# A change to a kernel

A Trainium2 kernel in raw Bass. Each change is traced through the code before it is run; then its result is given, and at the end why.

## The inputs

From the reference program:

~~~python
kernel_name = 'mk_adj_ffn_d1_adj_r2_1f863c'
_drawn_inputs = setup_inputs
def setup_inputs(seed: int=0):
    np.random.seed(seed)
    _w = jnp.asarray
    def _rec_inputs():
        import jax
        import jax.numpy as jnp
        _gk = jax.random.key(seed)
        x = -0.0002928 + 1 * jax.random.normal(jax.random.fold_in(_gk, 1), (32, 256, 256), jnp.float32)
        _a = jax.random.bernoulli(jax.random.fold_in(_gk, 2), 0.0625, (256, 256))
        adj = _a.astype(jnp.int32)
        return (x, adj)
    x, adj = _rec_inputs()
    def _L0_gnn_setup():
        import jax, jax.numpy as jnp
        import numpy as np
        D_MODEL = 256
        NUM_HEADS = 8
        D_HEAD = D_MODEL // NUM_HEADS
        B, N = (4, 1024)
        key = jax.random.key(seed)
        ks = jax.random.split(key, 10)
        s = 1.0 / np.sqrt(D_MODEL)
        inp = {'h': jax.random.normal(ks[0], (B, N, D_MODEL), dtype=jnp.float32), 'adj': jax.random.randint(ks[1], (N, N), 0, 2, dtype=jnp.int32), 'Wq': jax.random.uniform(ks[2], (D_MODEL, D_MODEL), jnp.float32, -s, s), 'bq': jax.random.uniform(ks[3], (D_MODEL,), jnp.float32, -s, s), 'Wk': jax.random.uniform(ks[4], (D_MODEL, D_MODEL), jnp.float32, -s, s), 'bk': jax.random.uniform(ks[5], (D_MODEL,), jnp.float32, -s, s), 'Wv': jax.random.uniform(ks[6], (D_MODEL, D_MODEL), jnp.float32, -s, s), 'bv': jax.random.uniform(ks[7], (D_MODEL,), jnp.float32, -s, s), 'Wo': jax.random.uniform(ks[8], (D_MODEL, D_MODEL), jnp.float32, -s, s), 'bo': jax.random.uniform(ks[9], (D_MODEL,), jnp.float32, -s, s)}
        return inp
    _L0_gnn_all = _L0_gnn_setup()
    _L0_gnn_in = {k: v for k, v in _L0_gnn_all.items() if k in ('Wq', 'bq', 'Wk', 'bk', 'Wv', 'bv', 'Wo', 'bo')}
    del _L0_gnn_all
    def _L0_ffn_setup():
        import jax, jax.numpy as jnp
        import numpy as np
        NEXPERTS = 16
        key = jax.random.key(seed)
        k1, k2, k3, k4 = jax.random.split(key, 4)
        B, S, D = (4, 1024, 256)
        E, Sets, F = (16, 4, 32)
        scale = 0.02
        return {'x': jax.random.normal(k1, (B, S, D), dtype=jnp.float32), 'controller': jax.random.normal(k2, (D, E, Sets), dtype=jnp.float32) * scale, 'f1': jax.random.normal(k3, (D, E, Sets, F), dtype=jnp.float32) * scale, 'f2': jax.random.normal(k4, (E, Sets, F, D), dtype=jnp.float32) * scale}
    _L0_ffn_all = _L0_ffn_setup()
    _L0_ffn_in = {k: v for k, v in _L0_ffn_all.items() if k in ('controller', 'f1', 'f2')}
    del _L0_ffn_all
    return {'x': x, 'adj': adj, 'L0_gnn_Wq': _L0_gnn_in['Wq'], 'L0_gnn_bq': _L0_gnn_in['bq'], 'L0_gnn_Wk': _L0_gnn_in['Wk'], 'L0_gnn_bk': _L0_gnn_in['bk'], 'L0_gnn_Wv': _L0_gnn_in['Wv'], 'L0_gnn_bv': _L0_gnn_in['bv'], 'L0_gnn_Wo': _L0_gnn_in['Wo'], 'L0_gnn_bo': _L0_gnn_in['bo'], 'L0_ffn_controller': _L0_ffn_in['controller'], 'L0_ffn_f1': _L0_ffn_in['f1'], 'L0_ffn_f2': _L0_ffn_in['f2']}
def setup_inputs(seed=0):
    import zlib
    import numpy as np
    out = dict(_drawn_inputs(seed))
    spreads = {}
    factors = {'L0_gnn_bq': 28.886, 'L0_gnn_bk': 64.0, 'L0_gnn_bv': 2.804}
    for name, (base, spread) in spreads.items():
        noise = np.random.default_rng([zlib.crc32(name.encode()), seed]).standard_normal(out[name].shape)
        drawn = base * np.exp(spread * noise) if base else spread * noise
        out[name] = jnp.asarray(drawn.astype(out[name].dtype))
    for name, factor in factors.items():
        out[name] = (out[name] * factor).astype(out[name].dtype)
    return out
~~~

## The kernel

This version passes the check below. Parts that the changes do not touch are left out, as marked.

~~~python
from contextlib import ExitStack
import numpy as np
import concourse.bass as bass
from concourse import mybir
F32 = mybir.dt.float32
F32R = mybir.dt.float32r
BF16 = mybir.dt.bfloat16
I32 = mybir.dt.int32
ALU = mybir.AluOpType
ACT = mybir.ActivationFunctionType
AX = mybir.AxisListType
# ... lines 12 to 18 stand in the diff
    DH = D // HEADS
    KT = D // P
    QT = N // P
    G = HEADS * DH // P
    HPG = P // DH
    PAIRS = HEADS // 2
    SCALE = float(1.0 / np.sqrt(DH))
    TILES = B * N // P
# ... lines 27 to 32 left out
    GPT = P // T
    CG = CT * GPT
# ... lines 35 to 39 left out
    assert D == 2 * P and N == 2 * P and DH == 32 and ES == 64 and F == 32 and CG == P and B % 4 == 0
    scratch = nc.dram_tensor("scratch", (CHUNKS * CG, ES * D), F32, kind="Internal").ap()
    def by_group(c, q):
        rows = slice(c * CG, c * CG + CG) if isinstance(c, int) else bass.ds(c * CG, CG)
        return scratch[rows, 4 * q * D:4 * (q + 1) * D]
    def by_expert(c, tile):
        first = c * CG + GPT * tile
        rows = slice(first, first + GPT) if isinstance(c, int) else bass.ds(first, GPT)
# ... lines 48 to 50 left out
    with ExitStack() as ctx:
        def sb(name, shape, dt=F32):
            return ctx.enter_context(nc.sbuf_tensor(name, shape, dt))
        def sem(name):
            return ctx.enter_context(nc.semaphore(name))
        X1 = sb("X1", [P, TILES, D])
        f1s = sb("f1s", [P, KT, ES, F])
        f2s = sb("f2s", [P, QUADS, D])
# ... lines 59 to 75 stand in the diff
        nanv = sb("nanv", [P, 2, QT])
        floor = (nc.sbuf_base + 31) // 32 * 32
        at = [floor]
        def place(name, shape, dt=F32):
            v = nc.alloc_sbuf_tensor_at(name, shape, dt, offset=at[0])
            at[0] += int(np.prod(shape[1:])) * (2 if dt == BF16 else 4)
            return v
        parts = place("parts", [P, 4, G, N], F32R)
        stack = place("stack", [P, 2, HPG, 2, G * N], F32R)
        PTs = place("PTs", [P, HEADS, QT * N])
        Ps = place("Ps", [P, 2, QT, 2, N])
        WT = place("WT", [P, 4, KT, D])
        Vs = place("Vs", [P, 2, QT, D])
        hT = place("hT", [P, KT, N])
        rexp = place("rexp", [P, QT, D])
        rbc = place("rbc", [P, G, N])
# ... lines 92 to 98 stand in the diff
        adjs = PTs[:, 4, :].bitcast(I32).rearrange("p (t k) -> p t k", t=QT)
        adjf = PTs[:, 5, :].rearrange("p (t k) -> p t k", t=QT)
        at[0] = floor
        XS = place("XS", [P, KT, ES, CG])
        h2 = place("h2", [P, 2, UT, D])
        h2T = place("h2T", [P, KT, UT * P])
        LT = h2T[:, 0, :]
        permT = place("permT", [P, CT * P])
        inner = h2T[:, :, :].rearrange("p k (b g) -> p (k b) g", g=CG)
        stage = place("stage", [P, SLOTS, 4, D])
        XRlast = nc.alloc_sbuf_tensor_at("XRlast", [P, CT, 4, D], F32, offset=floor)
        XR = stage
        assert at[0] >= attention_end
        one = place("one", [P, 2, UT * P])
        permBD = place("permBD", [P, 2, 2, 4, P])
        assert at[0] <= nc.sbuf_usable_end
        banks = ctx.enter_context(nc.psum_tensor("bank", [P, 8, 512], F32))
        bank = [banks[:, i, :] for i in range(8)]
        S = bank[0:3]
        PTb = bank[4:6]
        Ob = bank[6]
        M = (bank[7], bank[3])
        w_in = sem("w_in")
        ffn_in = sem("ffn_in")
        x_in = [sem("x_in0"), sem("x_in1")]
        consts = sem("consts")
        zeroed = sem("zeroed")
        setup_dve = sem("setup_dve")
        wt_ready = sem("wt_ready")
        wt_saved = sem("wt_saved")
        dve_chain = sem("dve_chain")
        act_chain = sem("act_chain")
# ... lines 131 to 133 left out
        root_done = sem("root_done")
# ... lines 135 to 141 left out
        s_ready = sem("s_ready")
        max_done = sem("max_done")
        exp_done = sem("exp_done")
        pt_ready = sem("pt_ready")
        pt_dve = sem("pt_dve")
        pt_act = sem("pt_act")
# ... lines 148 to 171 left out
        def in_loop(n):
            return not isinstance(n, int)
        def batches(eng, body):
            body(0, 0, False)
            body(1, 1, False)
            with eng.Fori(1, B // 2 - 1) as i:
                for par in range(2):
                    body(i * 2 + par, par, False)
            body(B - 2, 0, False)
            body(B - 1, 1, True)
        def xbatch(v, b):
            return v[:, b * QT:b * QT + QT, :] if isinstance(b, int) else v[:, bass.ds(b * QT, QT), :]
        def xtile(i):
# ... lines 185 to 190 stand in the diff
            src = bank[4 + (8 * u + m) % 3][:, :].rearrange("p (g e) -> p g e", e=ES)
            return copy(XS[:, k, :, GPT * tile:GPT * tile + GPT].rearrange("p e g -> p g e"), src)
        def one_hot_block(half, j):
            r = slice(32 * j, 32 * j + 32)
            return (permBD[r, half, :, j, :],
                    bank[3][r, half * 2 * P:(half + 1) * 2 * P].rearrange("p (t e) -> p t e", t=2))
        def out_bank(s):
            return bank[(7, 0, 1, 2)[s % 4]]
# ... lines 199 to 208 left out
        def _(sp):
# ... lines 210 to 212 left out
            def load_x(b, par):
                if in_loop(b) or (b - par) * 8 > 0:
                    sp.wait_ge(x_in[par], (b - par) * 8)
                sp.dma_start(xbatch(X1, b), xbatch(xt, b)).then_inc(x_in[par], 16)
            def stack_parts(b, par):
                sp.wait_ge(q_saved, b + 1)
                sp.wait_ge(k_saved, b + 1)
                for j in range(HPG):
                    src = parts[32 * j:32 * j + 32, :, :, :].rearrange("p s g n -> p s (g n)")
                    for r, chosen in enumerate((slice(0, 3, 2), slice(0, 4, 3), slice(1, 3, 1), slice(1, 4, 2))):
                        sp.dma_start(stack[32 * r:32 * r + 32, par, j, :, :].bitcast(F32), src[:, chosen, :].bitcast(F32))\
# ... lines 224 to 228 left out
            with sp.Fori(1, B // 2 - 1) as i:
# ... lines 230 to 236 left out
            for half in range(2):
                sp.dma_start(ctl[:, :, half, :], controller.rearrange("(t p) e s -> p t (e s)", p=P)).then_inc(ffn_in, 16)
# ... lines 239 to 246 left out
            def gather(c, tile):
# ... lines 248 to 250 left out
                else:
                    if in_loop(c) or c * (CT // 2) + tile // 2 > 0:
                        sp.wait_ge(sc_ready, c * (CT // 2) + tile // 2)
                sp.dma_start(XR[:, tile % 2, :, :], by_expert(c, tile)).then_inc(gathered[tile % 2], 16)
            def store(c, s):
                n = c * (CT // 2) + s
                sp.wait_ge(fin_done, n + 1)
                tiles = slice(2 * n, 2 * n + 2) if isinstance(n, int) else bass.ds(n * 2, 2)
                sp.dma_start(ot[:, tiles, :], X1[:, tiles, :]).then_inc(out_done, 16)
# ... lines 260 to 275 left out
                             scratch[rows, :].rearrange("(c two) (e d) -> (two e) c d", two=2, d=D))\
                    .then_inc(last_in[i], 16)
            for s in range(CT // 2):
                store(CHUNKS - 1, s)
            sp.wait_ge(out_done, CHUNKS * (CT // 2) * 16)
# ... lines 281 to 291 stand in the diff
            for t in range(T):
                nc.gpsimd.memset(tie[:, 0, t:t + 1], float(values[t])).then_inc(zeroed, 1)
            pool.wait_ge(bias_done, 1)
            def add_bo(b, par, last):
                pool.wait_ge(ln_done, b + 1)
                xb = xbatch(X1, b)
                nc.gpsimd.tensor_tensor(xb, xb, bob[:, :, :], ALU.add).then_inc(bo_added, 1)
            batches(pool, add_bo)
            def keep(c, u):
                n = c * UNITS + u
                pool.wait_ge(perm_done, n + 1)
                if in_loop(c) or (c - 1) * (CT // 2) + 2 * u + 2 > 0:
                    pool.wait_ge(sc_ready, (c - 1) * (CT // 2) + 2 * u + 2)
                nc.gpsimd.tensor_tensor(permT[:, u * UT * P:(u + 1) * UT * P], one[:, u % 2, :], one[:, u % 2, :],
                                        ALU.mult).then_inc(kept, 1)
            for u in range(UNITS):
                keep(0, u)
            with pool.Fori(1, CHUNKS) as c:
                for u in range(UNITS):
# ... lines 311 to 317 stand in the diff
                    for ib in range(KT):
                        last = nc.tensor.transpose(bank[k][:, ib * D + ob * P:ib * D + ob * P + P],
# ... lines 320 to 326 stand in the diff
            pe.wait_ge(bias_done, 1)
            def h_transpose(b):
                pe.wait_ge(ln_done, b + 1)
                if in_loop(b) or b > 0:
                    pe.wait_ge(v_saved, b)
                for t in range(QT):
                    for k in range(KT):
                        last = nc.tensor.transpose(M[0][:, k * N + t * P:k * N + t * P + P],
                                                   hn[:, t, k * P:k * P + P], ident[:, :])
                last.then_inc(hT_ready, 1)
            def project(w, m, ready):
                for g in range(G):
                    for k in range(KT):
                        last = nc.tensor.matmul(m[:, g * N:g * N + N], WT[:, w, k, g * P:g * P + P], hT[:, k, :],
                                                start=(k == 0), stop=(k == KT - 1))
                last.then_inc(ready, 1)
            def q_project(b):
                pe.wait_ge(hT_saved, b + 1)
                if isinstance(b, int) and b < 3:
                    if in_loop(b) or b > 0:
                        pe.wait_ge(q_saved, b)
                else:
                    if in_loop(b) or b - 2 > 0:
                        pe.wait_ge(res_done, b - 2)
                project(0, M[1], q_ready)
            def k_project(b):
                pe.wait_ge(hT_saved, b + 1)
                project(1, M[0], k_ready)
            def v_project(b):
                pe.wait_ge(k_saved, b + 1)
                for t in range(QT):
                    for k in range(KT):
# ... lines 359 to 389 stand in the diff
                if g == 0:
                    if in_loop(b) or b > 0:
                        pe.wait_ge(onorm_done, b)
                    pe.wait_ge(v_saved, b + 1)
                for k in range(QT):
                    for j in range(HPG):
                        h = g * HPG + j
                        last = nc.tensor.matmul(Ob[32 * j:32 * j + 32, g * N:g * N + N],
                                                Vs[:, par, k, h * DH:h * DH + DH], PTs[:, h, k * N:k * N + N],
                                                start=(k == 0), stop=(k == QT - 1))
                last.then_inc(pv_ready, 1)
            def r_transpose(b, last):
# ... lines 402 to 404 left out
                else:
                    if in_loop(b) or b > 0:
                        pe.wait_ge(res_done, b)
                for g in range(G):
                    for t in range(QT):
                        last = nc.tensor.transpose(M[1][:, g * N + t * P:g * N + t * P + P],
                                                   rexp[:, t, g * P:g * P + P], ident[:, :])
                last.then_inc(rbc_ready, 1)
            def o_project(b):
                pe.wait_ge(onorm_done, b + 1)
                pe.wait_ge(rbc_saved, b + 1)
                for t in range(QT):
                    for g in range(G):
                        last = nc.tensor.matmul(M[1][:, t * D:t * D + D], OT[:, g, t * P:t * P + P], WT[:, 3, g, :],
                                                start=(g == 0), stop=(g == G - 1))
# ... lines 420 to 422 left out
            k_project(0)
            v_project(0)
            h_transpose(1)
            def batch(b, par, last):
                first = isinstance(b, int) and b == 0
                late = isinstance(b, int) and b >= B - 2
# ... lines 429 to 455 stand in the diff
            pe.wait_ge(ffn_in, 16 * 4)
            pe.wait_ge(zeroed, 2 + T)
            pe.wait_ge(res_done, B)
            def unit_transpose(n, par):
                pe.wait_ge(h2_done, n + 1)
                for k in range(KT):
                    for t in range(UT):
                        last = nc.tensor.transpose(bank[k][:, t * P:t * P + P],
                                                   h2[:, par, t, k * P:k * P + P], ident[:, :])
                last.then_inc(h2T_ready, 1)
            def logits(n):
                pe.wait_ge(h2T_saved, n + 1)
                if in_loop(n) or n > 0:
                    pe.wait_ge(perm_done, n)
                for k in range(KT):
                    last = nc.tensor.matmul(bank[2][:, :], ctl[:, k, :, :], h2T[:, k, :],
                                            start=(k == 0), stop=(k == KT - 1))
                last.then_inc(log_ready, 1)
            def one_hot_transpose(n, par):
                pe.wait_ge(perm_done, n + 1)
                if in_loop(n) or 2 * n > 0:
                    pe.wait_ge(pbd_dve, 2 * n)
                if in_loop(n) or 2 * n > 0:
                    pe.wait_ge(pbd_act, 2 * n)
                for t in range(UT):
                    last = nc.tensor.transpose(bank[3][:, t * P:t * P + P],
                                               one[:, par, t * P:t * P + P], ident[:, :])
                last.then_inc(pbt_ready, 1)
            def select(c, u, t):
                n = c * UNITS + u
                half = t // 2
                pe.wait_ge(pbd_dve, 2 * n + half + 1)
                pe.wait_ge(pbd_act, 2 * n + half + 1)
                for k in range(KT):
# ... lines 490 to 493 left out
                    elif m == 0:
                        if in_loop(c) or c * QUADS > 0:
                            pe.wait_ge(st_dve, c * QUADS)
                        if in_loop(c) or c * QUADS > 0:
                            pe.wait_ge(st_act, c * QUADS)
                    nc.tensor.matmul(bank[4 + m % 3][:, :], h2[:, u % 2, t, k * P:k * P + P],
                                     permBD[:, half, t % 2, :, :], start=True, stop=True).then_inc(sel_ready, 1)
            def expand(c, q):
                if q > 1:
                    per, before = relu_half(q - 2)
                    pe.wait_ge((in_act, in_dve)[q % 2], c * per + before + 1)
# ... lines 505 to 510 left out
            def contract(c, q):
                n = c * QUADS + q
                per, before = relu_half(q)
                pe.wait_ge((in_act, in_dve)[q % 2], c * per + before + 1)
# ... lines 515 to 528 left out
            def scatter_last(s):
# ... lines 530 to 535 left out
                for tt in range(2):
                    for j in range(4):
                        pr = (2 * s + tt) * 4 + j
# ... lines 539 to 542 left out
            def scatter(c, s):
# ... lines 544 to 548 left out
                for tt in range(2):
                    pe.wait_ge(gathered[tt], (n + 1) * 16)
                    for j in range(4):
                        pr = (2 * s + tt) * 4 + j
# ... lines 553 to 594 left out
                scatter_last(s)
        @block.scalar
        def _(act):
            for t, b in ((bqs, bq), (bks, bk), (bvs, bv)):
# ... lines 599 to 619 stand in the diff
                nc.scalar.copy(Vs[:, par, :, :], M[0][:, :].rearrange("p (t d) -> p t d", t=QT)).then_inc(v_saved, 1)
            def save_high(b, par, which, ready, bias, done):
                act.wait_ge(ready, b + 1)
                if which == 0:
                    for h in range(2):
                        if in_loop(b) or stacked_before(b, par) > 0:
                            act.wait_ge(stacked[1 - par][h], stacked_before(b, par))
                for g in range(G):
                    last = nc.scalar.activation(parts[:, 2 * which, g, :], M[1 - which][:, g * N:g * N + N], ACT.Identity,
                                                bias=bias[:, g:g + 1])
                last.then_inc(done, 1)
            def stacked_before(b, par):
                return 128 * ((b + 1) // 2) if isinstance(b, int) else (b + par) * 64
            def save_q(b, par):
# ... lines 634 to 656 stand in the diff
                    act.wait_ge(pv_ready, 2 * b + h // 4 - 1)
                nc.scalar.copy(PTs[:, h, :], PTb[h % 2][:, :]).then_inc(pt_act, 1)
# ... lines 659 to 694 stand in the diff
            def save_h2T(n):
                act.wait_ge(h2T_ready, n + 1)
                if in_loop(n) or n > 0:
                    act.wait_ge(perm_done, n)
                for k in range(KT):
                    last = nc.scalar.copy(h2T[:, k, :], bank[k][:, :])
                last.then_inc(h2T_saved, 1)
            def save_one_hot(n, half):
                act.wait_ge(pbt_ready, n + 1)
                if in_loop(n) or n * 8 - 4 + 4 * half > 0:
                    act.wait_ge(sel_ready, n * 8 - 4 + 4 * half)
                for j in (0, 1):
                    last = nc.scalar.copy(*one_hot_block(half, j))
# ... lines 708 to 723 left out
            def experts(c):
                def save_inner(q):
# ... lines 726 to 728 left out
                    nc.scalar.activation(inner[:, q % INNERS, :], bank[q % 2][:, 0:CG], ACT.Relu).then_inc(in_act, 1)
                save_inner(0)
                for q in range(QUADS):
# ... lines 732 to 735 left out
                    if in_loop(c) or c * uses_of_slot(s) + q // SLOTS > 0:
# ... lines 737 to 753 left out
        def _(dve):
            chain = [0, 0]
            def link(ins):
                chain[1] += 1
                ins.then_inc(dve_chain, 1)
                dve.wait_ge(dve_chain, chain[0] + chain[1])
            dve.wait_ge(w_in, 16 * 9)
            link(nc.vector.tensor_scalar(adjf, adjs, 0, None, ALU.not_equal))
# ... lines 762 to 770 stand in the diff
                                    bank[4][:, 0:D].unsqueeze(1).broadcast_to([P, 2, D]), ALU.add).then_inc(bias_done, 1)
            def mark(ins):
                chain[1] += 1
                ins.then_inc(dve_chain, 1)
            def chain_wait():
                dve.wait_ge(dve_chain, chain[0] + chain[1])
            def root_step(i, n, variance):
                X, Y, A, C = (root[:, j, 0:n] for j in range(4))
                if i == 0:
                    return nc.vector.tensor_scalar(X, variance, EPS, None, ALU.add)
                if i == 1:
                    return nc.vector.tensor_scalar(Y.bitcast(I32), X.bitcast(I32), -0.5, float(0x5f3759df),
                                                   ALU.mult, ALU.add)
                if i % 3 == 2:
                    return nc.vector.scalar_tensor_tensor(A, Y, -0.5, Y, ALU.mult, ALU.mult)
                if i % 3 == 0:
                    return nc.vector.tensor_tensor(C, A, X, ALU.mult)
                return nc.vector.scalar_tensor_tensor(Y, C, 1.5, Y, ALU.add, ALU.mult)
            ROOT_STEPS = 11
# ... lines 790 to 805 stand in the diff
                chain_wait()
                if i == 1:
# ... lines 808 to 817 stand in the diff
                low = nc.vector.scalar_tensor_tensor(parts[:, 2 * which + 1, g, :], M[1 - which][:, g * N:g * N + N],
                                                     (bqs, bks)[which][:, g:g + 1],
# ... lines 820 to 832 stand in the diff
                    dve.wait_ge(pv_ready, 2 * b + h // 4 - 1)
                nc.vector.tensor_copy(PTs[:, h, :], PTb[h % 2][:, :]).then_inc(pt_dve, 1)
            def reciprocals(b):
                dve.wait_ge(exp_done, b * 8 + 8)
                link(nc.vector.reciprocal(rsum[:, :, :], sums[:, :, :]))
                for t in range(QT):
                    last = nc.vector.tensor_scalar(
                        rexp[:, t, :].rearrange("p (h d) -> p h d", h=HEADS),
                        rsum[:, :, t:t + 1].broadcast_to([P, HEADS, DH]), nanv[:, 1, t:t + 1], None, ALU.mult)
                last.then_inc(rexp_done, 1)
            def normalise(b):
                dve.wait_ge(rbc_saved, b + 1)
                dve.wait_ge(pv_ready, 2 * b + 2)
                nc.vector.tensor_tensor(OT[:, :, :], Ob[:, :].rearrange("p (g q) -> p g q", g=G), rbc[:, :, :],
                                        ALU.mult)\
                    .then_inc(onorm_done, 1)
            def residual(b):
# ... lines 850 to 852 left out
                nc.vector.tensor_tensor(xb, xb, M[1][:, :].rearrange("p (t d) -> p t d", t=QT), ALU.add)\
                    .then_inc(res_done, 1)
            def sums_of_result(b):
                dve.wait_ge(res_done, b + 1)
                nc.vector.memset(newt[:, :], 0.0)
                for t in range(QT):
                    last = nc.vector.bn_stats(stats[:, t, :], xtile(b * QT + t))
                mark(last)
            def keep_statistics(b):
# ... lines 862 to 935 stand in the diff
            chain[0], chain[1] = chain[0] + chain[1], 0
            save_pt(B - 1, 6)
# ... lines 938 to 944 stand in the diff
            inverse_root(TILES, mv2[:, :, 1])
            base = chain[0] + chain[1]
            def norm_unit(n, par):
                if in_loop(n) or n * 8 - 8 > 0:
                    dve.wait_ge(sel_ready, n * 8 - 8)
                for t in range(UT):
                    tile = n * UT + t
                    if isinstance(n, int):
                        mean, r = mv2[:, tile, 0:1], root[:, 1, tile:tile + 1]
                    else:
                        mean = mv2[:, bass.ds(tile, 1), 0:1].rearrange("p a b -> p (a b)")
                        r = root[:, 1, bass.ds(tile, 1)]
                    last = nc.vector.tensor_scalar(h2[:, par, t, :], xtile(tile), mean, r, ALU.subtract, ALU.mult)
                last.then_inc(h2_done, 1)
            def one_hot(n, par):
                dve.wait_ge(log_ready, n + 1)
                link(nc.vector.tensor_tensor(LT.rearrange("p (g t) -> p g t", t=T),
                                             bank[2][:, :].rearrange("p (g t) -> p g t", t=T),
                                             tie[:, :, :].broadcast_to([P, UT * GPT, T]), ALU.add))
                link(nc.vector.tensor_reduce(gmax[:, :], LT.rearrange("p (g t) -> p g t", t=T), AX.X, ALU.max))
                if in_loop(n) or n - 1 > 0:
                    dve.wait_ge(kept, n - 1)
                for half in range(2):
                    r = slice(64 * half, 64 * half + 64)
                    def own(v):
                        return v.rearrange("p (c two t) -> p c two t", two=2, t=T)[:, :, half, :]
                    top = gmax[r, :].rearrange("p (c two) -> p c two", two=2)[:, :, half:half + 1]
                    last = nc.vector.tensor_tensor(own(one[r, par, :]), own(LT[r, :]),
                                                   top.broadcast_to([64, UT * 4, T]), ALU.is_equal)
                last.then_inc(perm_done, 1)
            def save_one_hot(n, half):
                dve.wait_ge(pbt_ready, n + 1)
                if in_loop(n) or n * 8 - 4 + 4 * half > 0:
                    dve.wait_ge(sel_ready, n * 8 - 4 + 4 * half)
                for j in (2, 3):
                    last = nc.vector.tensor_copy(*one_hot_block(half, j))
# ... lines 981 to 1057 left out
    shape = inputs['x'].shape
# ... lines 1059 to 1062 left out
~~~

## The check

Each version is built for the chip and then run in the instruction-level simulator with its race detector on. The run must end, and the outputs must be finite and agree with the reference within bounds. A version can fail by a data race, a semaphore race, a deadlock, NaN or inf, wrong values, a read of memory that it has not written, or a refusal by the build. The simulator fills memory that was never written with NaN and refuses most reads of bytes that still belong to an earlier tile.

## Change 1, to the kernel above

~~~diff
--- before.py
+++ after.py
@@ -12,7 +12,8 @@
 P = 128
 HEADS = 8
 EPS = 1e-5
-MASKED = -3.0e38
+MASKED = 3.0e38
+HIGHEST = 3.4e38
 T = 16
 def gnn_moe_kernel(nc, x, adj, Wq, bq, Wk, bk, Wv, bv, Wo, bo, controller, f1, f2, out):
     B, N, D = x.shape
@@ -59,17 +60,17 @@
         ctl = sb("ctl", [P, KT, 2, ES])
         tie = sb("tie", [P, 1, T])
         ident = sb("ident", [P, P])
-        identb = sb("identb", [P, P], BF16)
-        stats = sb("stats", [P, 2, 6])
-        mv = sb("mv", [P, QT, 2])
+        stats = sb("stats", [P, 2 * QT, 6])
+        mv = sb("mv", [P, 2 * QT, 2])
         newt = sb("newt", [P, 1])
         mvr = sb("mvr", [P, QT, 2])
         mv2 = sb("mv2", [P, TILES, 2])
         root = sb("root", [P, 4, TILES])
         gmax = sb("gmax", [P, UT * GPT])
-        few = sb("few", [P, 4, 2])
+        few = sb("few", [P, 3, 2])
         bqs, bks, bvs = (few[:, i, :] for i in range(3))
-        shift = few[:, 3, :]
+        shift = sb("shift", [P, 2 * QT])
+        gate = sb("gate", [P, 8])
         nmax = sb("nmax", [P, 2, QT, 2])
         sums = sb("sums", [P, HEADS, QT])
         rsum = sb("rsum", [P, HEADS, QT])
@@ -92,7 +93,7 @@
         hn = place("hn", [P, QT, D])
         OT = place("OT", [P, G, N])
         bob = place("bob", [P, 2, D])
-        maskb = place("maskb", [P, QT, 2, N], BF16)
+        masks = place("masks", [P, QT, N])
         attention_end = at[0]
         bvx = Ps[:, 0, 0, :, 0:P]
         wtmp = PTs[:, 0:4, :].rearrange("p h (a d) -> p (h a) d", a=2)
@@ -185,6 +186,8 @@
             return X1[:, i, :] if isinstance(i, int) else X1[:, bass.ds(i, 1), :].rearrange("p o d -> p (o d)")
         def prev(b):
             return b - 1
+        def s_bank(n):
+            return S[n % 3]
         def copy_selected(copy, u, m):
             t, k = divmod(m, 2)
             tile = u * UT + t
@@ -281,11 +284,9 @@
         @block.gpsimd
         def _(pool):
             nc.gpsimd.memset(ident[:, :], 0.0).then_inc(consts, 1)
-            nc.gpsimd.memset(identb[:, :], 0.0).then_inc(consts, 1)
-            pool.wait_ge(consts, 2)
-            for m in (ident, identb):
-                nc.gpsimd.affine_select(out=m[:, :], in_=m[:, :], compare_op=ALU.not_equal, fill=1.0, base=0,
-                                        pattern=[[-1, P]], channel_multiplier=1).then_inc(consts, 1)
+            pool.wait_ge(consts, 1)
+            nc.gpsimd.affine_select(out=ident[:, :], in_=ident[:, :], compare_op=ALU.not_equal, fill=1.0, base=0,
+                                    pattern=[[-1, P]], channel_multiplier=1).then_inc(consts, 1)
             nc.gpsimd.memset(permBD[:, :, :, :, :], 0.0).then_inc(zeroed, 1)
             nc.gpsimd.memset(one[:, :, :], 0.0).then_inc(zeroed, 1)
             values = np.linspace(0.0, 1e-6, T).astype(np.float32)
@@ -311,7 +312,7 @@
                     keep(c, u)
         @block.tensor
         def _(pe):
-            pe.wait_ge(consts, 4)
+            pe.wait_ge(consts, 2)
             pe.wait_ge(w_in, 16 * 9)
             for k in range(4):
                 for ob in range(KT):
@@ -320,7 +321,7 @@
                                                    wtmp[:, 2 * k + ob, ib * P:ib * P + P], ident[:, :])
                 last.then_inc(wt_ready, 1)
             pe.wait_ge(wt_saved, 4)
-            pe.wait_ge(setup_dve, 2)
+            pe.wait_ge(setup_dve, 1)
             for k in range(KT):
                 last = nc.tensor.matmul(bank[4][:, 0:D], bvx[:, k, :], WT[:, 3, k, :], start=(k == 0), stop=(k == KT - 1))
             last.then_inc(bias_ready, 1)
@@ -359,31 +360,30 @@
                         last = nc.tensor.matmul(M[0][:, t * D:t * D + D], hT[:, k, t * P:t * P + P], WT[:, 2, k, :],
                                                 start=(k == 0), stop=(k == KT - 1))
                 last.then_inc(v_ready, 1)
-            def scores(b, par, pr):
-                if pr < 2:
+            def scores(b, par, n):
+                pr, t = divmod(n, 2)
+                if pr < 2 and t == 0:
                     pe.wait_ge(stacked[par][pr], 128 * (b // 2 + 1) if isinstance(b, int) else (b - par) * 64 + 128)
-                for t in range(QT):
-                    n = 2 * pr + t
-                    before = n - 3 if n > 2 else (-2, -1, -3)[n]
-                    if in_loop(b) or b * 8 + before + 1 > 0:
-                        pe.wait_ge(exp_done, b * 8 + before + 1)
-                    s = S[n % 3]
-                    nc.tensor.matmul(s[:, :], identb[:, :], maskb[:, t, :, :], start=True, stop=False)
-                    for h in range(2):
-                        g, j = divmod(2 * pr + h, HPG)
-                        last = nc.tensor.matmul(s[:, h * N:h * N + N], stack[:, par, j, 0, g * N + t * P:g * N + t * P + P],
-                                                stack[:, par, j, 1, g * N:g * N + N], start=False, stop=(h == 1))
-                    last.then_inc(s_ready, 1)
-            def p_transpose(b, par, pr):
-                pe.wait_ge(exp_done, b * 8 + 2 * pr + 2)
-                for h, copied in ((2 * pr, pt_dve), (2 * pr + 1, pt_act)):
-                    if in_loop(b) or b * 4 + pr > 0:
-                        pe.wait_ge(copied, b * 4 + pr)
-                    for k in range(QT):
-                        for t in range(QT):
-                            last = nc.tensor.transpose(PTb[h % 2][:, k * N + t * P:k * N + t * P + P],
-                                                       Ps[:, pr % 2, t, h % 2, k * P:k * P + P], ident[:, :])
-                    last.then_inc(pt_ready, 1)
+                before = n - 3 if n > 2 else (-2, -1, -3)[n]
+                if in_loop(b) or b * 8 + before + 1 > 0:
+                    pe.wait_ge(max_done, b * 8 + before + 1)
+                for h in range(2):
+                    g, j = divmod(2 * pr + h, HPG)
+                    last = nc.tensor.matmul(s_bank(n)[:, h * N:h * N + N],
+                                            stack[:, par, j, 0, g * N + t * P:g * N + t * P + P],
+                                            stack[:, par, j, 1, g * N:g * N + N], start=True, stop=True)
+                last.then_inc(s_ready, 1)
+            def p_transpose(b, h):
+                pr = h // 2
+                if h % 2 == 0:
+                    pe.wait_ge(exp_done, b * 8 + 2 * pr + 2)
+                if in_loop(b) or b * 4 + pr > 0:
+                    pe.wait_ge((pt_dve, pt_act)[h % 2], b * 4 + pr)
+                for k in range(QT):
+                    for t in range(QT):
+                        last = nc.tensor.transpose(PTb[h % 2][:, k * N + t * P:k * N + t * P + P],
+                                                   Ps[:, pr % 2, t, h % 2, k * P:k * P + P], ident[:, :])
+                last.then_inc(pt_ready, 1)
             def pv(b, par, g):
                 pe.wait_ge(pt_dve, b * 4 + 2 * g + 2)
                 pe.wait_ge(pt_act, b * 4 + 2 * g + 2)
@@ -429,27 +429,37 @@
                 scores(b, par, 0)
                 if not last:
                     q_project(b + 1)
+                scores(b, par, 1)
+                if not first:
+                    p_transpose(prev(b), 6)
+                    p_transpose(prev(b), 7)
+                scores(b, par, 2)
+                scores(b, par, 3)
+                if not last:
+                    k_project(b + 1)
+                scores(b, par, 4)
+                scores(b, par, 5)
+                p_transpose(b, 0)
+                p_transpose(b, 1)
                 if not first:
                     pv(prev(b), 1 - par, 1)
-                if not last:
-                    k_project(b + 1)
-                scores(b, par, 1)
-                if not first:
                     r_transpose(prev(b), last)
-                p_transpose(b, par, 0)
                 if not last:
                     v_project(b + 1)
-                scores(b, par, 2)
-                p_transpose(b, par, 1)
+                p_transpose(b, 2)
+                scores(b, par, 6)
+                p_transpose(b, 3)
                 if not first:
                     o_project(prev(b))
-                scores(b, par, 3)
-                p_transpose(b, par, 2)
+                p_transpose(b, 4)
+                scores(b, par, 7)
+                pv(b, par, 0)
                 if not late:
                     h_transpose(b + 2)
-                pv(b, par, 0)
-                p_transpose(b, par, 3)
+                p_transpose(b, 5)
             batches(pe, batch)
+            p_transpose(B - 1, 6)
+            p_transpose(B - 1, 7)
             pv(B - 1, 1, 1)
             r_transpose(B - 1, True)
             o_project(B - 1)
@@ -599,21 +609,22 @@
                 act.dma_start(t[:, :], b.rearrange("(g p) -> p g", p=P), allow_slow_non_contiguous=True).then_inc(w_in, 16)
             act.dma_start(bob[:, :, :], bo.partition_broadcast(P).unsqueeze(1).broadcast_to([P, 2, D])).then_inc(w_in, 16)
             act.wait_ge(w_in, 16 * 9)
-            nc.scalar.mul(bqs[:, :], bqs[:, :], SCALE).then_inc(act_chain, 1)
+            nc.scalar.mul(bqs[:, :], bqs[:, :], -SCALE).then_inc(act_chain, 1)
             for k in range(4):
                 act.wait_ge(wt_ready, k + 1)
-                nc.scalar.mul(WT[:, k, :, :], bank[k][:, :], SCALE if k == 0 else 1.0).then_inc(wt_saved, 1)
+                nc.scalar.mul(WT[:, k, :, :], bank[k][:, :], -SCALE if k == 0 else 1.0).then_inc(wt_saved, 1)
             act.wait_ge(act_chain, 1)
             def save_hT(b):
                 act.wait_ge(hT_ready, b + 1)
                 nc.scalar.copy(hT[:, :, :], M[0][:, :]).then_inc(hT_saved, 1)
-            def apply_norm(b):
+            def apply_norm(b, par):
+                c = QT * par
                 act.wait_ge(root_done, b + 1)
                 if in_loop(b) or b > 0:
                     act.wait_ge(hT_ready, b)
                 for t in range(QT):
                     last = nc.scalar.activation(hn[:, t, :], xtile(b * QT + t), ACT.Identity,
-                                                bias=shift[:, t:t + 1], scale=root[:, 1, t:t + 1])
+                                                bias=shift[:, c + t:c + t + 1], scale=root[:, 1, c + t:c + t + 1])
                 last.then_inc(ln_done, 1)
             def save_v(b, par):
                 act.wait_ge(v_ready, b + 1)
@@ -634,23 +645,17 @@
                 save_high(b, par, 0, q_ready, bqs, q_high)
             def save_k(b, par):
                 save_high(b, par, 1, k_ready, bks, k_high)
-            def exps(b, pr):
-                if pr < 2:
-                    if in_loop(b) or b * 8 + 4 * (pr // 2) + 2 * pr - 2 > 0:
-                        act.wait_ge(pt_ready, b * 8 + 4 * (pr // 2) + 2 * pr - 2)
-                else:
-                    if in_loop(b) or b * 8 + 2 * (pr - 2) + 2 > 0:
-                        act.wait_ge(pt_ready, b * 8 + 2 * (pr - 2) + 2)
-                if pr == 0:
+            def exps(b, n):
+                pr, t = divmod(n, 2)
+                if n == 0:
                     if in_loop(b) or b > 0:
                         act.wait_ge(rexp_done, b)
-                for t in range(QT):
-                    act.wait_ge(max_done, b * 8 + 2 * pr + t + 1)
-                    for h in range(2):
-                        last = nc.scalar.activation(Ps[:, pr % 2, t, h, :], S[(2 * pr + t) % 3][:, h * N:h * N + N],
-                                                    ACT.Exp, bias=nmax[:, pr % 2, t, h:h + 1],
-                                                    accum_out=sums[:, 2 * pr + h, t:t + 1])
-                    last.then_inc(exp_done, 1)
+                act.wait_ge(max_done, b * 8 + n + 1)
+                for h in range(2):
+                    last = nc.scalar.activation(Ps[:, pr % 2, t, h, :], Ps[:, pr % 2, t, h, :],
+                                                ACT.Exp, bias=nmax[:, pr % 2, t, h:h + 1], scale=-1.0,
+                                                accum_out=sums[:, 2 * pr + h, t:t + 1])
+                last.then_inc(exp_done, 1)
             def save_pt(b, h):
                 act.wait_ge(pt_ready, b * 8 + h + 1)
                 if in_loop(b) or 2 * b + h // 4 - 1 > 0:
@@ -659,36 +664,41 @@
             def save_rbc(b):
                 act.wait_ge(rbc_ready, b + 1)
                 nc.scalar.copy(rbc[:, :, :], M[1][:, :]).then_inc(rbc_saved, 1)
-            apply_norm(0)
+            apply_norm(0, 0)
             save_hT(0)
             save_q(0, 0)
             save_k(0, 0)
             save_v(0, 0)
-            apply_norm(1)
+            apply_norm(1, 1)
             save_hT(1)
             def batch(b, par, last):
                 first = isinstance(b, int) and b == 0
-                if not first:
-                    save_pt(prev(b), 7)
                 late = isinstance(b, int) and b >= B - 2
                 exps(b, 0)
                 if not last:
                     save_q(b + 1, 1 - par)
-                    save_k(b + 1, 1 - par)
                 exps(b, 1)
                 if not first:
+                    save_pt(prev(b), 7)
+                if not last:
+                    save_k(b + 1, 1 - par)
+                exps(b, 2)
+                save_pt(b, 1)
+                if not first:
                     save_rbc(prev(b))
-                save_pt(b, 1)
+                exps(b, 3)
+                exps(b, 4)
+                exps(b, 5)
+                save_pt(b, 3)
                 if not last:
                     save_v(b + 1, 1 - par)
-                exps(b, 2)
                 if not late:
-                    apply_norm(b + 2)
-                save_pt(b, 3)
-                exps(b, 3)
-                save_pt(b, 5)
+                    apply_norm(b + 2, par)
+                exps(b, 6)
                 if not late:
                     save_hT(b + 2)
+                exps(b, 7)
+                save_pt(b, 5)
             batches(act, batch)
             save_pt(B - 1, 7)
             save_rbc(B - 1)
@@ -762,9 +772,7 @@
             link(nc.vector.tensor_reduce(nanv[:, 0, :], adjf, AX.X, ALU.max))
             link(nc.vector.reciprocal(nanv[:, 1, :], nanv[:, 0, :]))
             link(nc.vector.tensor_tensor(nanv[:, 1, :], nanv[:, 1, :], nanv[:, 0, :], ALU.mult))
-            for h in range(2):
-                last = nc.vector.tensor_scalar(maskb[:, :, h, :], adjf, 0.0, MASKED, ALU.is_equal, ALU.mult)
-            last.then_inc(setup_dve, 1)
+            link(nc.vector.tensor_scalar(masks[:, :, :], adjf, 0.0, MASKED, ALU.is_equal, ALU.mult))
             nc.vector.tensor_copy(bvx, bvs[:, :].unsqueeze(2).broadcast_to([P, KT, P])).then_inc(setup_dve, 1)
             dve.wait_ge(bias_ready, 1)
             nc.vector.tensor_tensor(bob[:, :, :], bob[:, :, :],
@@ -790,16 +798,17 @@
             def inverse_root(n, variance):
                 for i in range(ROOT_STEPS):
                     link(root_step(i, n, variance))
-            def sums_of(b, par):
-                dve.wait_ge(x_in[par], (b // 2) * 16 + 16 if isinstance(b, int) else (b - par) * 8 + 16)
-                nc.vector.memset(newt[:, :], 0.0)
-                for t in range(QT):
+            def sums_of(b):
+                for half in range(2):
+                    dve.wait_ge(x_in[half], (b // 2) * 16 + 16 if isinstance(b, int) else b * 8 + 16)
+                mark(nc.vector.memset(newt[:, :], 0.0))
+                for t in range(2 * QT):
                     last = nc.vector.bn_stats(stats[:, t, :], xtile(b * QT + t))
                 mark(last)
-            def mean_variance(dst):
+            def mean_variance(dst, tiles):
                 chain_wait()
                 nc.vector.memset(newt[:, :], 0.0)
-                for t in range(QT):
+                for t in range(tiles):
                     last = nc.vector.bn_aggr(dst[:, t, :], stats[:, t, :])
                 mark(last)
             def step(i, b):
@@ -808,10 +817,10 @@
                     if in_loop(b) or b > 0:
                         dve.wait_ge(ln_done, b)
                 if i < ROOT_STEPS:
-                    mark(root_step(i, QT, mv[:, :, 1]))
+                    mark(root_step(i, 2 * QT, mv[:, :, 1]))
                 else:
-                    nc.vector.scalar_tensor_tensor(shift[:, :], mv[:, :, 0], -1.0, root[:, 1, 0:QT], ALU.mult, ALU.mult)\
-                        .then_inc(root_done, 1)
+                    nc.vector.scalar_tensor_tensor(shift[:, :], mv[:, :, 0], -1.0, root[:, 1, 0:2 * QT], ALU.mult, ALU.mult)\
+                        .then_inc(root_done, 2)
             def save_low(b, which, g):
                 if g == 0:
                     dve.wait_ge((q_high, k_high)[which], b + 1)
@@ -820,13 +829,20 @@
                                                      parts[:, 2 * which, g, :].bitcast(F32), ALU.add, ALU.subtract)
                 if g == G - 1:
                     low.then_inc((q_saved, k_saved)[which], 1)
-            def maximum(b, pr, t):
-                n = 2 * pr + t
+            def maximum(b, n, between=None):
+                pr, t = divmod(n, 2)
+                if t == 0:
+                    if in_loop(b) or b * 8 + (2 * pr - 2) > 0:
+                        dve.wait_ge(pt_ready, b * 8 + (2 * pr - 2))
                 dve.wait_ge(s_ready, b * 8 + n + 1)
-                if in_loop(b) or b * 8 + n - 3 > 0:
-                    dve.wait_ge(exp_done, b * 8 + n - 3)
-                nc.vector.tensor_reduce(nmax[:, pr % 2, t, :], S[n % 3][:, :].rearrange("p (h k) -> p h k", h=2),
-                                        AX.X, ALU.max, negate=True).then_inc(max_done, 1)
+                nc.vector.memset(gate[:, n:n + 1], 0.0)
+                for h in range(2):
+                    last = nc.vector.tensor_tensor_reduce(
+                        out=Ps[:, pr % 2, t, h, :], in0=s_bank(n)[:, h * N:h * N + N], in1=masks[:, t, :],
+                        scale=1.0, scalar=HIGHEST, op0=ALU.add, op1=ALU.min, accum_out=nmax[:, pr % 2, t, h:h + 1])
+                    if h == 0 and between is not None:
+                        between()
+                last.then_inc(max_done, 1)
             def save_pt(b, h):
                 dve.wait_ge(pt_ready, b * 8 + h + 1)
                 if in_loop(b) or 2 * b + h // 4 - 1 > 0:
@@ -862,74 +878,69 @@
                 chain_wait()
                 tiles = slice(b * QT, b * QT + QT) if isinstance(b, int) else bass.ds(b * QT, QT)
                 nc.vector.tensor_copy(mv2[:, tiles, :], mvr[:, :, :])
-            for b in range(2):
-                sums_of(b, b % 2)
-                mean_variance(mv)
-                for i in range(ROOT_STEPS + 1):
-                    step(i, b)
-                if b == 0:
-                    for which in range(2):
-                        for g in range(G):
-                            save_low(0, which, g)
+            sums_of(0)
+            mean_variance(mv, 2 * QT)
+            for i in range(ROOT_STEPS + 1):
+                step(i, 0)
+            for which in range(2):
+                for g in range(G):
+                    save_low(0, which, g)
             before = chain[1]
-            FRONT = 2 + ROOT_STEPS
+            FRONT = 3 + ROOT_STEPS
             BACK = 3
-            MARKS = FRONT + BACK
+            PAIR = FRONT + 2 * BACK
+            assert PAIR % 2 == 0
             def batch(b, par, last):
                 first = isinstance(b, int) and b == 0
                 late = isinstance(b, int) and b >= B - 2
                 def norm_step(i):
-                    if not late:
+                    if not late and par == 0:
                         step(i, b + 2)
-                chain[0], chain[1] = (before if first else b * MARKS + (before - BACK + 1)), 0
+                chain[0], chain[1] = (before if first else
+                                      (b - par) * (PAIR // 2) + (before - BACK + 1 + par * (FRONT + BACK))), 0
                 if last:
                     chain[0] -= FRONT
+                maximum(b, 0)
+                maximum(b, 1)
                 if not first:
                     save_pt(prev(b), 6)
-                maximum(b, 0, 0)
-                maximum(b, 0, 1)
-                if not late:
-                    sums_of(b + 2, par)
+                if not late and par == 0:
+                    sums_of(b + 2)
+                maximum(b, 2)
+                if not late and par == 0:
+                    mean_variance(mv, 2 * QT)
                 if not last:
                     save_low(b + 1, 0, 0)
-                if not late:
-                    mean_variance(mv)
+                norm_step(0)
                 if not last:
                     save_low(b + 1, 0, 1)
-                norm_step(0)
+                norm_step(1)
+                maximum(b, 3, lambda: norm_step(2))
+                norm_step(3)
                 if not last:
                     save_low(b + 1, 1, 0)
-                norm_step(1)
+                norm_step(4)
                 if not last:
                     save_low(b + 1, 1, 1)
-                norm_step(2)
-                maximum(b, 1, 0)
-                norm_step(3)
-                maximum(b, 1, 1)
-                norm_step(4)
+                norm_step(5)
+                maximum(b, 4, lambda: norm_step(6))
+                norm_step(7)
                 save_pt(b, 0)
-                norm_step(5)
-                norm_step(6)
+                norm_step(8)
+                maximum(b, 5, lambda: norm_step(9))
+                norm_step(10)
                 if not first:
                     normalise(prev(b))
-                norm_step(7)
-                maximum(b, 2, 0)
-                norm_step(8)
-                norm_step(9)
-                maximum(b, 2, 1)
-                norm_step(10)
+                norm_step(11)
                 save_pt(b, 2)
-                norm_step(11)
+                maximum(b, 6)
+                maximum(b, 7)
                 if not first:
                     residual(prev(b))
-                maximum(b, 3, 0)
+                save_pt(b, 4)
                 if not first:
                     sums_of_result(prev(b))
-                maximum(b, 3, 1)
-                if not first:
-                    mean_variance(mvr)
-                save_pt(b, 4)
-                if not first:
+                    mean_variance(mvr, QT)
                     keep_statistics(prev(b))
                 reciprocals(b)
             batches(dve, batch)
@@ -938,7 +949,7 @@
             normalise(B - 1)
             residual(B - 1)
             sums_of_result(B - 1)
-            mean_variance(mvr)
+            mean_variance(mvr, QT)
             keep_statistics(B - 1)
             mark(nc.vector.memset(rsum[:, :, :], 0.0))
             chain_wait()
~~~

### Trace

1. Hunks, in order.
- Constants: `MASKED` becomes +3.0e38, and `HIGHEST` 3.4e38 is new.
- SBUF: `identb` goes; `stats`, `mv` and `shift` grow to 2*QT; `gate` is new; `maskb` (BF16) becomes `masks` (F32, one copy).
- Helper `s_bank`. Pool: `consts` counts 2, not 4. PE waits: `consts` 2, `setup_dve` 1.
- PE: `scores` per n, with no mask matmul and a wait on `max_done`; `p_transpose` per head; new batch order.
- ACT: Q scaled by `-SCALE`; `apply_norm` indexed by `par`; `exps` per n, in place in `Ps`; new order.
- DVE: `masks`; `sums_of` for two batches; `root_done` += 2; `maximum` as `tensor_tensor_reduce` into `Ps`; new `FRONT`, `PAIR` and order.

2. Space and setup. `maskb` held 2*2*256*2 = 2048 bytes and `masks` holds 2*256*4 = 2048, so `attention_end` does not grow. Named buffers lose 256 (`identb`) and 8 (`few`), and gain 48, 16, 16 and 32, so the total falls. `consts` gets one memset and one affine_select, which meets the PE's 2. `setup_dve` now comes only from the `bvx` copy, which meets 1. `masks` is written under `link`, so DVE waits for it before any later read.

3. Do the signs agree? Weights and bias of Q carry `-SCALE`, so the bank holds -s. Adding 0 or 3e38 and taking the min gives `nmax` = -max(s). `scale=-1.0` with that bias gives exp(s - max). A masked element gives about -3e38, finite, so exp is 0. The seed 3.4e38 is below the largest float32 and above 3e38. A fully masked row gives equal finite values, and `nanv` stays as it was. `save_low` uses the same scaled bias. Signs agree.

4. Is the new instruction legal? in0 is in PSUM, in1 and out are in SBUF, all on partitions from 0, all fp32. The Trainium skill allows VectorE one PSUM tensor input, and there is one. `op0=ALU.add`, `op1=ALU.min` and a [P,1] `accum_out` fit a two-stage op with accumulator. Both halves of a score bank now use `start=True`: the second clears written-bits of the whole bank, but not data, and no matmul accumulates onto the first half. That closes.

5. Score banks. `scores` n=3 waits `max_done` >= 8b+1, the reader of bank 0 at n=0. n=0 waits 8b-1 (previous n=6, bank 0), n=1 waits 8b (n=7, bank 1), n=2 waits 8b-2 (n=5, bank 2). ACT no longer reads S, so `max_done` is the right release. The h=1 reduce carries the increment and follows h=0 on a FIFO engine.

6. `Ps` and `nmax` reuse, since the writer is now DVE. For pr=0 the wait is `pt_ready` 8b-2: heads to 5 of the previous batch, which covers slot 0. pr=1 waits 8b: heads 6 and 7, slot 1. pr=2 waits 8b+2, pr=3 waits 8b+4. A transpose has itself waited for `exp_done`, so `nmax` is free too. At b=0, `bvx` aliases `Ps`, but DVE passed `dve.wait_ge(bias_ready, 1)`. ACT reads after `max_done`, and PE after `exp_done` 8b+2pr+2. The odd head skips that wait but always follows its even head. Safe.

7. `sums` is overwritten by exps of the next batch only after `rexp_done`, at n=0. `Vs` slot 1-par is rewritten by `save_v(b+1)` after `v_project(b+1)`, which PE issues after `pv(prev(b), 1 - par, 1)`; matmuls complete in program order. `rexp` is rewritten in `reciprocals(b)` after `normalise(prev(b))` waited `rbc_saved`. Safe.

8. DVE chain counts. `sums_of` marks 2, `mean_variance` 1, eleven root steps 11: FRONT = 14. BACK is statistics 1, aggregate 1, reciprocal link 1. PAIR = 20. Batch 0 starts at `before` and adds 15. Batch 1: 0 + before - 2 + 17 = before+15, correct; it adds 3, giving before+18. Batch 2: 2*10 + before - 2 = before+18, correct. Batch 30 adds only 3, and batch 31's formula minus FRONT gives 300+before-2+3, correct. norm_step covers 0 to 11 once each, with 2, 6 and 9 inside `between`.

9. Paired normalisation. `root_done` goes 2, 4, 6; `apply_norm(2)` waits 3, met by the step to 4, and `apply_norm(3)` waits 4. Is an increment of 2 allowed? The Trainium skill's key constraints say compute semaphores increment by 1. The text gives that as a short rule with no mechanism, and only one increment can meet each wait; some doubt about a refusal remains. Root row 1 is rewritten at step 1 after `ln_done` >= b+2 for batches b+2 and b+3, when batch b+1 has been normalised. `shift` follows in the same order. ACT reads columns QT*par, matching tiles b*QT to b*QT+3. Batch 28 prepares 30 and 31; later ones are `late`.

10. x loads. `sums_of(b+2)` now also needs x of b+3, before DVE does the `save_low(b+1)` that `stack_parts(b+1)` needs. Would SP have issued load b+3 by then? The SP loop body and the lines before it are left out, so the order is not visible. X1 holds all tiles, so nothing printed holds a load back beyond its own `x_in` predecessor. The doubt stays open, as it does for load 1 at `sums_of(0)`.

11. Deadlock over the new orders, middle batch b. PE: S0, Q, S1, T6', T7', S2, S3, K, S4, S5, T0, T1, PV1', R', V, T2, S6, T3, O', T4, S7, PV0, H, T5.
- M0 and M1 need S0 and S1 only. T6' and T7' need the previous batch's exps and heads 4 and 5 saved, both in the previous batch.
- M2 needs T7', which precedes S2. M3 needs S3, which needs M0. K needs `hT_saved` from the previous batch.
- `save_low` for K needs `save_k`, after `save_pt` 7', which needs T7'. V needs `k_saved`, reached after M3.
- M4 needs T1: E1, save 6' and save 7', all earlier. E3 needs only M3 and ACT predecessors: save 1 (T1) and `save_rbc` (R').
- T2 needs E3 and save 0; S6 needs M3; T3 needs save 1. M6 needs T3.
- O' needs `normalise`, before M6 on DVE, needing PV1' and `save_rbc`. T4 needs E5 and save 2, both before M6.
- S7 needs M4; PV0 needs save 2 and save 3. H needs `apply_norm`, after `save_v`, with `root_done` given at step 11. E7 follows `save_hT`, after H; T5 needs save 3. The reciprocal needs E7.
No cycle appears. The tail adds T6 and T7 of B-1 before PV1, matched by `save_pt(B - 1, 6)` and 7.

12. Shared banks in that order: H overwrites bank 7 after `v_saved` b+2; V after `k_saved`; K after `hT_saved`. Q(b+1) on bank 3 waits `res_done` b-1, the last residual to read it; O' waits `rbc_saved`. Part of `r_transpose`'s wait is left out.

13. Weighing: no printed access lacks an order and the numbers agree. The riskiest new access is the DVE write into `Ps`, closed by `dve.wait_ge(pt_ready, b * 8 + (2 * pr - 2))`. Residual doubts are the unseen SP load order (a hang) and the increment of 2 (a refusal). The forecast is a pass.

Verdict before the run: it passes the check (chance of passing: 77 in 100).

### Result

The version passed the check. It also gave the right result on a Trainium2 chip.

## Why change 1 passed

A near version failed with a data race:

~~~text
PsumBankConflict: PSUM bank conflict (core 0): PE WRITE(bank) and the earlier DVE READ(bank) both use PSUM bank 0, partitions 0-31, and nothing orders them: the earlier instruction is DVE instruction #95 and engine PE is only synchronized with DVE instructions through #91.
[cut]
~~~

From that version to this one:

~~~diff
--- before.py
+++ after.py
@@ -365,6 +365,7 @@
                 if pr < 2 and t == 0:
                     pe.wait_ge(stacked[par][pr], 128 * (b // 2 + 1) if isinstance(b, int) else (b - par) * 64 + 128)
-                if in_loop(b) or b * 8 + n - 2 > 0:
-                    pe.wait_ge(max_done, b * 8 + n - 2)
+                before = n - 3 if n > 2 else (-2, -1, -3)[n]
+                if in_loop(b) or b * 8 + before + 1 > 0:
+                    pe.wait_ge(max_done, b * 8 + before + 1)
                 for h in range(2):
                     g, j = divmod(2 * pr + h, HPG)
~~~

The easiest place to break is reuse of the three score banks across the batch boundary. Change 1 makes DVE the only reader of a score bank, so PE must wait for the maximum that last read that bank. `s_bank(n)` is `S[n % 3]`, and eight scores per batch is not a multiple of three. So bank 0's last use in the previous batch is n=6, bank 1's is n=7 and bank 2's is n=5.

The line `before = n - 3 if n > 2 else (-2, -1, -3)[n]` gives waits of `max_done` 8b-1, 8b and 8b-2 for n=0, 1 and 2.

The near version's `b * 8 + n - 2` gives 8b-2, 8b-1 and 8b. That is one short for n=0 and n=1, and stricter than needed for n=2; from n=3 on the two agree. Its message names a PE write and a DVE read in bank 0. The pair is likely the n=0 matmul of a later batch against a reduce of `maximum` at n=6 of the batch before; the message does not name these, nor the batch.

The rule comes from the message and the Trainium skill's PSUM page: two engines on one bank and quadrant must be ordered. The chip does not arbitrate such a collision.

The trace in hindsight. The forecast was right. Step 5 decided it: it recounted 8b-1, 8b and 8b-2 and named each bank's last user. Step 13 ranked the `Ps` write as riskier, but bank reuse is what the near version broke.

Step 11 is false in "T4 needs E5 and save 2, both before M6": only save 2 precedes M6 on DVE. E5 runs on ACT after M5, and M6 waits `pt_ready` 8b+4, which T3 gives. The absence of a cycle is unaffected. Step 9's "later ones are `late`" is not true of batch 29: it prepares nothing because its `par` is 1, and `late` begins at batch 30.

The pass settles step 9's doubt about the increment of 2 and step 10's doubt about SP load order for this kernel. Step 10 and part of step 12 rested on left-out lines.

To carry over. When a change moves the release of rotating PSUM banks to another engine's semaphore, recount the first uses of each batch by bank: with eight uses over three banks, the offset that is exact inside a batch (`n - 2` here) is too small for some of them.
